# Group-norm statistics split by channel half: separate input loads, records, PSUM banks and inverse deviations, with the LoRA product reordered

A Trainium2 kernel in raw Bass, reviewed for correctness before it was run.

## The reference

~~~python
import numpy as np
import jax
import jax.numpy as jnp
def _softmax(x, axis=-1):
    return jax.nn.softmax(x, axis=axis)
def _gelu(x):
    return jax.nn.gelu(x, approximate=True)
def _silu(x):
    return jax.nn.silu(x)
def _sigmoid(x):
    return jax.nn.sigmoid(x)
def _layernorm(x, axis=-1, eps=1e-05):
    m = jnp.mean(x, axis=axis, keepdims=True)
    v = jnp.var(x, axis=axis, keepdims=True)
    return (x - m) / jnp.sqrt(v + eps)
def _scatter_add(tgt, idx, src, axis=0):
    return tgt.at[idx].add(src)
def _segment_sum(src, seg, n):
    return jax.ops.segment_sum(src, seg, n)
kernel_name = 'mk_conv_preact_d2_conv_nhwc768_r4_aff2fd'
def setup_inputs(seed: int=0):
    np.random.seed(seed)
    _w = jnp.asarray
    def _rec_inputs():
        import jax
        import jax.numpy as jnp
        _gk = jax.random.key(seed)
        x = -0.0005963 + 1.001 * jax.random.normal(jax.random.fold_in(_gk, 1), (1, 16, 16, 192), jnp.float32)
        return x
    x = _rec_inputs()
    def _L0_conv_setup():
        import jax, jax.numpy as jnp
        import numpy as np
        B, H, W = (1, 16, 16)
        NUM_HEADS, KEY_DIM = (12, 16)
        C = NUM_HEADS * KEY_DIM
        def get_rel_pos(q_size, k_size, rel_pos):
            coords = jnp.arange(q_size)[:, None] - jnp.arange(k_size)[None, :] + (k_size - 1)
            return rel_pos[coords]
        key = jax.random.key(seed)
        ks = jax.random.split(key, 11)
        s = 0.02
        return {'x': jax.random.normal(ks[0], (B, H, W, C), jnp.float32), 'wq': jax.random.normal(ks[1], (C, C), jnp.float32) * s, 'bq': jnp.zeros((C,), jnp.float32), 'wk': jax.random.normal(ks[2], (C, C), jnp.float32) * s, 'bk': jnp.zeros((C,), jnp.float32), 'wv': jax.random.normal(ks[3], (C, C), jnp.float32) * s, 'bv': jnp.zeros((C,), jnp.float32), 'wo': jax.random.normal(ks[4], (C, C), jnp.float32) * s, 'bo': jnp.zeros((C,), jnp.float32), 'rel_pos_h': jax.random.normal(ks[5], (2 * H - 1, KEY_DIM), jnp.float32) * s, 'rel_pos_w': jax.random.normal(ks[6], (2 * W - 1, KEY_DIM), jnp.float32) * s}
    _L0_conv_all = _L0_conv_setup()
    _L0_conv_in = {k: v for k, v in _L0_conv_all.items() if k in ('wq', 'bq', 'wk', 'bk', 'wv', 'bv', 'wo', 'bo', 'rel_pos_h', 'rel_pos_w')}
    del _L0_conv_all
    def _L1_conv_setup():
        import jax, jax.numpy as jnp
        import numpy as np
        DIM = 192
        NUM_HEADS = 12
        HEAD_DIM = DIM // NUM_HEADS
        H = W = 16
        RANK = 4
        LORA_SCALING = 1.0 / RANK
        def _get_rel_pos(size, rel_pos):
            coords = jnp.arange(size)[:, None] - jnp.arange(size)[None, :] + (size - 1)
            return rel_pos[coords]
        key = jax.random.key(seed)
        ks = jax.random.split(key, 11)
        s = 0.02
        return {'x': jax.random.normal(ks[0], (1, H, W, DIM), dtype=jnp.float32), 'W_qkv': jax.random.normal(ks[1], (3 * DIM, DIM), dtype=jnp.float32) * s, 'b_qkv': jax.random.normal(ks[2], (3 * DIM,), dtype=jnp.float32) * s, 'A_q': jax.random.normal(ks[3], (RANK, DIM), dtype=jnp.float32) * s, 'B_q': jax.random.normal(ks[4], (DIM, RANK), dtype=jnp.float32) * s, 'A_v': jax.random.normal(ks[5], (RANK, DIM), dtype=jnp.float32) * s, 'B_v': jax.random.normal(ks[6], (DIM, RANK), dtype=jnp.float32) * s, 'rel_h': jax.random.normal(ks[7], (2 * H - 1, HEAD_DIM), dtype=jnp.float32) * s, 'rel_w': jax.random.normal(ks[8], (2 * W - 1, HEAD_DIM), dtype=jnp.float32) * s, 'W_proj': jax.random.normal(ks[9], (DIM, DIM), dtype=jnp.float32) * s, 'b_proj': jax.random.normal(ks[10], (DIM,), dtype=jnp.float32) * s}
    _L1_conv_all = _L1_conv_setup()
    _L1_conv_in = {k: v for k, v in _L1_conv_all.items() if k in ('W_qkv', 'b_qkv', 'A_q', 'B_q', 'A_v', 'B_v', 'rel_h', 'rel_w', 'W_proj', 'b_proj')}
    del _L1_conv_all
    return {'x': x, 'L0_conv_wq': _L0_conv_in['wq'], 'L0_conv_bq': _L0_conv_in['bq'], 'L0_conv_wk': _L0_conv_in['wk'], 'L0_conv_bk': _L0_conv_in['bk'], 'L0_conv_wv': _L0_conv_in['wv'], 'L0_conv_bv': _L0_conv_in['bv'], 'L0_conv_wo': _L0_conv_in['wo'], 'L0_conv_bo': _L0_conv_in['bo'], 'L0_conv_rel_pos_h': _L0_conv_in['rel_pos_h'], 'L0_conv_rel_pos_w': _L0_conv_in['rel_pos_w'], 'L1_conv_W_qkv': _L1_conv_in['W_qkv'], 'L1_conv_b_qkv': _L1_conv_in['b_qkv'], 'L1_conv_A_q': _L1_conv_in['A_q'], 'L1_conv_B_q': _L1_conv_in['B_q'], 'L1_conv_A_v': _L1_conv_in['A_v'], 'L1_conv_B_v': _L1_conv_in['B_v'], 'L1_conv_rel_h': _L1_conv_in['rel_h'], 'L1_conv_rel_w': _L1_conv_in['rel_w'], 'L1_conv_W_proj': _L1_conv_in['W_proj'], 'L1_conv_b_proj': _L1_conv_in['b_proj']}
def reference(x, L0_conv_wq, L0_conv_bq, L0_conv_wk, L0_conv_bk, L0_conv_wv, L0_conv_bv, L0_conv_wo, L0_conv_bo, L0_conv_rel_pos_h, L0_conv_rel_pos_w, L1_conv_W_qkv, L1_conv_b_qkv, L1_conv_A_q, L1_conv_B_q, L1_conv_A_v, L1_conv_B_v, L1_conv_rel_h, L1_conv_rel_w, L1_conv_W_proj, L1_conv_b_proj):
    import jax
    import jax.numpy as jnp
    def _L0_conv_ref(x, wq, bq, wk, bk, wv, bv, wo, bo, rel_pos_h, rel_pos_w):
        import jax, jax.numpy as jnp
        import numpy as np
        B, H, W = (1, 16, 16)
        NUM_HEADS, KEY_DIM = (12, 16)
        C = NUM_HEADS * KEY_DIM
        def get_rel_pos(q_size, k_size, rel_pos):
            coords = jnp.arange(q_size)[:, None] - jnp.arange(k_size)[None, :] + (k_size - 1)
            return rel_pos[coords]
        Bn, Hh, Ww, Cc = x.shape
        nh, kd = (NUM_HEADS, KEY_DIM)
        scale = kd ** 0.5
        def proj_heads(w, b):
            y = x @ w + b
            y = y.reshape(Bn, Hh * Ww, nh, kd).transpose(0, 2, 1, 3)
            return y.reshape(Bn * nh, Hh * Ww, kd)
        q = proj_heads(wq, bq)
        k = proj_heads(wk, bk)
        v = proj_heads(wv, bv)
        attn = jnp.einsum('bqd,bkd->bqk', q * scale, k)
        Rh = get_rel_pos(Hh, Hh, rel_pos_h)
        Rw = get_rel_pos(Ww, Ww, rel_pos_w)
        rq = q.reshape(Bn * nh, Hh, Ww, kd)
        rel_h = jnp.einsum('bhwc,hkc->bhwk', rq, Rh)
        rel_w = jnp.einsum('bhwc,wkc->bhwk', rq, Rw)
        attn = attn.reshape(Bn * nh, Hh, Ww, Hh, Ww) + rel_h[..., :, None] + rel_w[..., None, :]
        attn = jax.nn.softmax(attn.reshape(Bn * nh, Hh * Ww, Hh * Ww), axis=-1)
        out = attn @ v
        out = out.reshape(Bn, nh, Hh, Ww, kd).transpose(0, 2, 3, 1, 4).reshape(Bn, Hh, Ww, Cc)
        return out @ wo + bo
    def _L1_conv_ref(x, W_qkv, b_qkv, A_q, B_q, A_v, B_v, rel_h, rel_w, W_proj, b_proj):
        import jax, jax.numpy as jnp
        import numpy as np
        DIM = 192
        NUM_HEADS = 12
        HEAD_DIM = DIM // NUM_HEADS
        H = W = 16
        RANK = 4
        LORA_SCALING = 1.0 / RANK
        def _get_rel_pos(size, rel_pos):
            coords = jnp.arange(size)[:, None] - jnp.arange(size)[None, :] + (size - 1)
            return rel_pos[coords]
        B, h, w, dim = x.shape
        nh, hd = (NUM_HEADS, HEAD_DIM)
        scale = hd ** (-0.5)
        n = h * w
        xf = x.reshape(B, n, dim)
        qkv = xf @ W_qkv.T + b_qkv
        dq = xf @ A_q.T @ B_q.T * LORA_SCALING
        dv = xf @ A_v.T @ B_v.T * LORA_SCALING
        qkv = qkv.at[..., :dim].add(dq).at[..., 2 * dim:].add(dv)
        qkv = qkv.reshape(B, n, 3, nh, hd).transpose(2, 0, 3, 1, 4).reshape(3, B * nh, n, hd)
        q, k, v = (qkv[0], qkv[1], qkv[2])
        attn = q * scale @ jnp.swapaxes(k, -2, -1)
        Rh = _get_rel_pos(h, rel_h)
        Rw = _get_rel_pos(w, rel_w)
        r_q = q.reshape(B * nh, h, w, hd)
        bias_h = jnp.einsum('bhwc,hkc->bhwk', r_q, Rh)
        bias_w = jnp.einsum('bhwc,wkc->bhwk', r_q, Rw)
        attn = (attn.reshape(B * nh, h, w, h, w) + bias_h[:, :, :, :, None] + bias_w[:, :, :, None, :]).reshape(B * nh, n, n)
        attn = jax.nn.softmax(attn, axis=-1)
        out = (attn @ v).reshape(B, nh, h, w, hd).transpose(0, 2, 3, 1, 4).reshape(B, h, w, dim)
        return out @ W_proj.T + b_proj
    def _gn(v, G=32, eps=1e-05):
        B_, H_, W_, C_ = v.shape
        g = v.reshape(B_, H_, W_, G, C_ // G)
        m = jnp.mean(g, axis=(1, 2, 4), keepdims=True)
        s = jnp.var(g, axis=(1, 2, 4), keepdims=True)
        return ((g - m) / jnp.sqrt(s + eps)).reshape(v.shape)
    def _ln_c(v, eps=1e-06):
        m = jnp.mean(v, axis=-1, keepdims=True)
        s = jnp.var(v, axis=-1, keepdims=True)
        return (v - m) / jnp.sqrt(s + eps)
    def _ln_t(v, eps=1e-05):
        m = jnp.mean(v, axis=-1, keepdims=True)
        s = jnp.var(v, axis=-1, keepdims=True)
        return (v - m) / jnp.sqrt(s + eps)
    def _to_tokens(v):
        B_, H_, W_, C_ = v.shape
        return v.reshape(B_, H_ * W_, C_)
    def _from_tokens(t, like):
        return t.reshape(like.shape)
    x = x + _L0_conv_ref(_gn(x), L0_conv_wq, L0_conv_bq, L0_conv_wk, L0_conv_bk, L0_conv_wv, L0_conv_bv, L0_conv_wo, L0_conv_bo, L0_conv_rel_pos_h, L0_conv_rel_pos_w)
    x = x + _L1_conv_ref(_gn(x), L1_conv_W_qkv, L1_conv_b_qkv, L1_conv_A_q, L1_conv_B_q, L1_conv_A_v, L1_conv_B_v, L1_conv_rel_h, L1_conv_rel_w, L1_conv_W_proj, L1_conv_b_proj)
    return x
_drawn_inputs = setup_inputs
def setup_inputs(seed=0):
    import zlib
    import numpy as np
    out = dict(_drawn_inputs(seed))
    spreads = {'L0_conv_bq': (0.0, 0.8),
     'L0_conv_bk': (0.0, 0.8),
     'L0_conv_bv': (0.0, 0.297),
     'L0_conv_bo': (0.0, 0.1)}
    factors = {'L0_conv_wq': 4.806,
     'L0_conv_wk': 4.626,
     'L0_conv_wv': 4.274,
     'L0_conv_rel_pos_h': 8.0,
     'L0_conv_rel_pos_w': 8.0,
     'L1_conv_W_qkv': 6.584,
     'L1_conv_b_qkv': 8.0,
     'L1_conv_A_q': 8.0,
     'L1_conv_B_q': 8.0,
     'L1_conv_A_v': 8.0,
     'L1_conv_B_v': 8.0,
     'L1_conv_rel_h': 8.0,
     'L1_conv_rel_w': 8.0,
     'L1_conv_W_proj': 5.146,
     'L1_conv_b_proj': 2.79}
    for name, (base, spread) in spreads.items():
        noise = np.random.default_rng([zlib.crc32(name.encode()), seed]).standard_normal(out[name].shape)
        drawn = base * np.exp(spread * noise) if base else spread * noise
        out[name] = jnp.asarray(drawn.astype(out[name].dtype))
    for name, factor in factors.items():
        out[name] = (out[name] * factor).astype(out[name].dtype)
    return out
~~~

## The kernel before

This version passed the check below.

~~~python
from contextlib import ExitStack
import concourse.bass as bass
from concourse import mybir
F32 = mybir.dt.float32
F32R = mybir.dt.float32r
ALU = mybir.AluOpType
ACT = mybir.ActivationFunctionType
AX = mybir.AxisListType
LAYERS = 2
P = 128
HW = 16
T = HW * HW
TT = T // P
C = 192
CH = 96
NC = C // CH
NH = 12
D = C // NH
G4 = 4
NG = NH // G4
PAIRS = NH // 2
GROUP = C // 32
R = 2 * HW - 1
RANK = 4
EPS = 1e-5
SCALE = [float(D) ** 0.5, float(D) ** -0.5]
LORA_SCALE = 1.0 / RANK
VW = 32
def attention_layers(nc, x, w_in0, w_out0, w_in1, w_out1, lora, rel, out):
    ctx = ExitStack()
    with ctx:
        def sb(name, shape, dt=F32):
            return ctx.enter_context(nc.sbuf_tensor(name, shape, dt))
        def sem(name):
            return ctx.enter_context(nc.semaphore(name))
        ident = sb("ident", [P, P])
        ident_r = sb("ident_r", [P, P], F32R)
        busy = sb("busy", [P, P], mybir.dt.bfloat16)
        group = sb("group", [CH, CH])
        member = sb("member", [CH, GROUP])
        warm = sb("warm", [1, 1])
        pow_exp = sb("pow_exp", [CH, NC])
        onehot = sb("onehot", [P, HW, HW])
        head_mask = sb("head_mask", [P, G4])
        pick_q = sb("pick_q", [P, G4, 64], F32R)
        pick_k = sb("pick_k", [P, G4, 64], F32R)
        pick_rh = sb("pick_rh", [P, G4, 64], F32R)
        pick_rl = sb("pick_rl", [P, G4, 64], F32R)
        ones4_raw = sb("ones4_raw", [P, 2, P])
        ones4 = sb("ones4", [P, 2, P], F32R)
        win = [sb(f"win{l}", [CH + 1, NC, 3 * C]) for l in range(LAYERS)]
        wout = [sb(f"wout{l}", [P, 2, C]) for l in range(LAYERS)]
        lora_ab = sb("lora_ab", [RANK, 4, C])
        lora_rows = sb("lora_rows", [P, 4, C])
        rel_raw = sb("rel_raw", [P, LAYERS, 2 * R])
        rel_hi = sb("rel_hi", [P, LAYERS, 2 * R], F32R)
        rel_lo = sb("rel_lo", [P, LAYERS, 2 * R], F32R)
        table = [sb(f"table{l}", [P, 2, 2, R, G4], F32R) for l in range(LAYERS)]
        xt = [sb(f"xt{l}", [CH, NC, T]) for l in range(LAYERS)]
        stats = sb("stats", [CH, LAYERS, NC, 6])
        spread = sb("spread", [CH, NC, GROUP, 6])
        eps_records = sb("eps_records", [CH, NC, GROUP, 6])
        mv = sb("mv", [CH, LAYERS, NC, 2])
        rstd = sb("rstd", [CH, LAYERS, NC])
        xn = sb("xn", [CH + 1, NC, T])
        zq = sb("zq", [P, NG, T], F32R)
        zk = sb("zk", [P, NG, T], F32R)
        va = sb("va", [P, TT, NH, VW])
        rr_hi = sb("rr_hi", [P, NG, T], F32R)
        rr_lo = sb("rr_lo", [P, NG, T], F32R)
        qs = sb("qs", [P, NH, T], F32R)
        ks = sb("ks", [P, NH, T], F32R)
        nm = sb("nm", [P, PAIRS, 2, TT])
        nmhl = sb("nmhl", [P, PAIRS, TT, 2, 2], F32R)
        nmt = sb("nmt", [P, PAIRS, T], F32R)
        pt = sb("pt", [P, PAIRS, 2, TT, T])
        ot = sb("ot", [P, NG, T])
        rinv = sb("rinv", [P, NG, TT, G4])
        on = sb("on", [P, TT, C])
        ont = sb("ont", [P, 2, T])
        res = sb("res", [P, TT, C])
        ps = ctx.enter_context(nc.psum_tensor("ps", [P, 8, 512], F32))
        ld_x, ld_rel, ld_lora, stored = (sem(n) for n in ("ld_x", "ld_rel", "ld_lora", "stored"))
        ld_win = [sem(f"ld_win{l}") for l in range(LAYERS)]
        ld_wout = [sem(f"ld_wout{l}") for l in range(LAYERS)]
        zeroed, made_ident, made_group, made_ones4, made_ones, made_va = (sem(n) for n in (
            "zeroed", "made_ident", "made_group", "made_ones4", "made_ones", "made_va"))
        made_member, made_mask, made_pick = (sem(n) for n in ("made_member", "made_mask", "made_pick"))
        pick_zero, made_keys, made_ident_r, made_busy = (sem(n) for n in (
            "pick_zero", "made_keys", "made_ident_r", "made_busy"))
        (gn_ps, qk_ps, v_ps, rel_ps, k_ps, q_ps, r_ps, s_ps, st_ps, nmt_ps, o_ps, oq_ps, ont_ps,
         y_ps, lora_ps) = (sem(n) for n in (
            "gn_ps", "qk_ps", "v_ps", "rel_ps", "k_ps", "q_ps", "r_ps", "s_ps", "st_ps", "nmt_ps",
            "o_ps", "oq_ps", "ont_ps", "y_ps", "lora_ps"))
        (warmed, xt_sb, relhi_sb, z_hi, rr_hi_sb, moved_act, nmt_sb, p_sb, ont_sb,
         ot_act, res_act) = (sem(n) for n in (
            "warmed", "xt_sb", "relhi_sb", "z_hi", "rr_hi_sb", "moved_act", "nmt_sb", "p_sb",
            "ont_sb", "ot_act", "res_act"))
        (rello_sb, tab_sb, bn, spread_sb, mv_sb, xn_sb, z_lo, v_sb, rr_lo_sb, moved_dve,
         max_sb, nm_hi, nm_lo, ot_sb, ri_sb, on_sb, wl_sb, res_dve) = (sem(n) for n in (
            "rello_sb", "tab_sb", "bn", "spread_sb", "mv_sb", "xn_sb", "z_lo", "v_sb",
            "rr_lo_sb", "moved_dve", "max_sb", "nm_hi", "nm_lo", "ot_sb", "ri_sb", "on_sb",
            "wl_sb", "res_dve"))
        rstd_sb = sem("rstd_sb")
        nmt_zero, lora_zero, lora_sb = sem("nmt_zero"), sem("lora_zero"), sem("lora_sb")
        X_BANK = [3, 4]
        GN_BANK = 6
        V_BANK = [3, 0]
        REL_BANK = 4
        K_BANK, Q_BANK, R_BANK = [0, 1, 2], [3, 5, 2], [4, 6, 7]
        S_BANK = [0, 1]
        ST_BANK = [3, 5]
        O_BANK, NM_BANK = [2, 2, 1], 7
        ONT_BANK = [7, 2]
        Y_BANK = 3
        LORA_BANK = [0, 7]
        ACT_MOVES = [("k", 0, 0), ("k", 1, 0), ("k", 1, 1), ("k", 2, 0), ("k", 2, 1),
                     ("q", 0, 0), ("r", 0, 0), ("q", 1, 0), ("q", 1, 1), ("r", 1, 0), ("r", 1, 1),
                     ("r", 2, 0), ("r", 2, 1), ("q", 2, 0), ("q", 2, 1)]
        DVE_MOVES = [("k", 0, 1), ("q", 0, 1), ("r", 0, 1)]
        BUSY_WITH_MAXIMA = [8, 5]
        BUSY_AT_START = 33
        BUSY_BEFORE_RECORDS, BUSY_BEFORE_QK = [0, 8], [18, 2]
        ON_ROWS = [P, C - P]
        out_tokens = out.rearrange("b h w c -> (b h w) c").rearrange("(t p) c -> p t c", p=P)
        block = ctx.enter_context(nc.Block())
        @block.sync
        def _(sp):
            sp.dma_start(xt[0][:, :, :], x.rearrange("(k p) t -> p k t", p=CH)).then_inc(ld_x, 16)
            for l, (w_in, w_out) in enumerate(((w_in0, w_out0), (w_in1, w_out1))):
                for ic in range(NC):
                    sp.dma_start(win[l][0:CH, ic, :], w_in[ic * CH:(ic + 1) * CH, :]).then_inc(ld_win[l], 16)
                sp.dma_start(win[l][CH:CH + 1, 0, :], w_in[C:C + 1, :]).then_inc(ld_win[l], 16)
                if l == 0:
                    sp.dma_start(rel_raw[:, :, :], rel).then_inc(ld_rel, 16)
                    sp.dma_start(lora_ab[:, :, :], lora).then_inc(ld_lora, 16)
                sp.dma_start(wout[l][:, 0, :], w_out[0:P, :]).then_inc(ld_wout[l], 16)
                sp.dma_start(wout[l][0:C - P, 1, :], w_out[P:C, :]).then_inc(ld_wout[l], 16)
                sp.dma_start(wout[l][C - P:C - P + 1, 1, :], w_out[C:C + 1, :]).then_inc(ld_wout[l], 16)
            sp.wait_ge(res_act, 1)
            sp.wait_ge(res_dve, 1)
            sp.dma_start(out_tokens, res[:, :, :]).then_inc(stored, 16)
            sp.wait_ge(stored, 16)
        def rel_src(which, half):
            v = ps[0:64, REL_BANK + 2 * which + half, 0:8 * NG * HW]
            if which == 0:
                return v.rearrange("p (h g w) -> p g h w", g=NG, w=HW)
            return v.rearrange("p (w g h) -> p g h w", g=NG, h=HW)
        def rel_dst(tile, which, half):
            v = tile[64 * which:64 * which + 64, :, :].rearrange("p g (h w) -> p g h w", w=HW)
            return v[:, :, 8 * half:8 * half + 8, :] if which == 0 else v[:, :, :, 8 * half:8 * half + 8]
        def chunk_rows(which, g):
            m = 64 * (g + NG * which)
            return ps[m % P:m % P + 64, m // P, 0:T]
        def move_args(l, move):
            kind, g, odd = move
            bank, tile, r, done = {"k": (K_BANK, ks, 0, k_ps), "q": (Q_BANK, qs, 0, q_ps),
                                   "r": (R_BANK, qs, 64, r_ps)}[kind]
            return (tile[r:r + 64, G4 * g + odd:G4 * g + odd + 3:2, :],
                    ps[64 * odd:64 * odd + 64, bank[g], :].rearrange("p (u t) -> p u t", t=T),
                    done, NG * l + g + 1)
        @block.gpsimd
        def _(pool):
            def inverse_deviation(l):
                pool.wait_ge(mv_sb, NC * l + NC)
                pool.tensor_tensor(rstd[:, l, :], mv[:, l, :, 1], pow_exp[:, :],
                                   ALU.pow).then_inc(rstd_sb, 1)
            pool.memset(ident[:, :], 0.0).then_inc(zeroed, 1)
            pool.wait_ge(zeroed, 1)
            pool.affine_select(out=ident[:, :], in_=ident[:, :], compare_op=ALU.not_equal, fill=1.0,
                               base=0, pattern=[[-1, P]], channel_multiplier=1).then_inc(made_ident, 1)
            pool.memset(group[:, :], 1.0).then_inc(zeroed, 1)
            pool.wait_ge(zeroed, 2)
            gv = group[:, :].rearrange("p (g k) -> p g k", k=GROUP)
            pool.affine_select(out=gv, in_=gv, compare_op=ALU.is_ge, fill=0.0, base=0,
                               pattern=[[-GROUP, CH // GROUP], [0, GROUP]],
                               channel_multiplier=1).then_inc(zeroed, 1)
            pool.wait_ge(zeroed, 3)
            pool.affine_select(out=gv, in_=gv, compare_op=ALU.is_ge, fill=0.0, base=GROUP - 1,
                               pattern=[[GROUP, CH // GROUP], [0, GROUP]],
                               channel_multiplier=-1).then_inc(made_group, 1)
            pool.memset(pow_exp[:, :], -0.5).then_inc(zeroed, 1)
            pool.memset(onehot[:, :, :], 0.0).then_inc(zeroed, 1)
            for n, steps in enumerate(([-1, 0], [0, -1], [-1, 0], [0, -1])):
                pool.wait_ge(zeroed, 5 + n)
                pool.affine_select(out=onehot[:, :, :], in_=onehot[:, :, :], compare_op=ALU.not_equal,
                                   fill=1.0, base=-(64 + D * n), pattern=[[s_, HW] for s_ in steps],
                                   channel_multiplier=1).then_inc(zeroed, 1)
            inverse_deviation(0)
            pool.wait_ge(xn_sb, NC)
            pool.memset(va[:, :, :, D:VW], 0.0).then_inc(zeroed, 1)
            pool.memset(ones4_raw[:, :, :], 1.0).then_inc(zeroed, 1)
            pool.wait_ge(zeroed, 11)
            pool.memset(va[:, :, :, D:D + 1], 1.0).then_inc(made_va, 1)
            pool.affine_select(out=ones4_raw[:, :, :], in_=ones4_raw[:, :, :],
                               compare_op=ALU.is_ge, fill=0.0, base=0, pattern=[[-2, 2], [0, P]],
                               channel_multiplier=1).then_inc(zeroed, 1)
            pool.wait_ge(zeroed, 12)
            pool.affine_select(out=ones4[:, :, :], in_=ones4_raw[:, :, :],
                               compare_op=ALU.is_ge, fill=0.0, base=1, pattern=[[2, 2], [0, P]],
                               channel_multiplier=-1).then_inc(made_ones4, 1)
            pool.memset(nmt[:, :, :].bitcast(F32), 0.0).then_inc(nmt_zero, 1)
            pool.memset(lora_rows[:, :, :], 0.0).then_inc(lora_zero, 1)
            pool.wait_ge(lora_zero, 1)
            pool.wait_ge(ld_lora, 16)
            pool.tensor_copy(lora_rows[0:RANK, :, :], lora_ab[:, :, :]).then_inc(lora_sb, 1)
            pool.wait_ge(lora_sb, 1)
            def split_maxima(l, p):
                by_tile = nm[:, p, :, :].rearrange("p a t -> p t a")
                pool.wait_ge(max_sb, NH * l + 2 * p + 2)
                pool.tensor_copy(nmhl[:, p, :, :, 0], by_tile).then_inc(nm_hi, 1)
                pool.wait_ge(nm_hi, PAIRS * l + p + 1)
                pool.tensor_tensor(nmhl[:, p, :, :, 1], by_tile, nmhl[:, p, :, :, 0].bitcast(F32),
                                   ALU.subtract).then_inc(nm_lo, 1)
            for p in range(PAIRS):
                split_maxima(0, p)
            inverse_deviation(1)
            for p in range(PAIRS):
                split_maxima(1, p)
        @block.scalar
        def _(act):
            def copy(dst, src, scale=1.0):
                return act.activation(dst, src, ACT.Copy, scale=scale)
            def layer_input():
                for ic in range(NC):
                    act.wait_ge(bn, NC + ic + 1)
                    copy(xt[1][:, ic, :], ps[0:CH, X_BANK[ic], 0:T]).then_inc(xt_sb, 1)
            act.activation(warm[:, :], nc.const_aps.scalar_like(0.0, warm[:, :]), ACT.Exp).then_inc(warmed, 1)
            act.wait_ge(made_ident, 1)
            by_head = ident[:, :].rearrange("p (s j c) -> p j s c", s=2, j=G4)
            by_pos = ident[:, :].rearrange("p (k j) -> p j k", j=G4)
            copy(ident_r[:, :], ident[:, :]).then_inc(made_ident_r, 1)
            for n in range(2):
                copy(pick_k[:, :, :].rearrange("p j (s r c) -> p r j s c", s=2, r=2)[:, n],
                     by_head).then_inc(made_pick, 1)
            act.wait_ge(ld_rel, 16)
            for l in range(LAYERS):
                copy(rel_hi[:, l, :], rel_raw[:, l, :], scale=1.0 / SCALE[l]).then_inc(relhi_sb, 1)
            for n in range(2):
                copy(pick_q[:, :, :].rearrange("p j (r s c) -> p r j s c", s=2, r=2)[:, n],
                     by_head).then_inc(made_pick, 1)
            copy(pick_rh[:, :, 0:32], by_pos).then_inc(made_pick, 1)
            copy(pick_rl[:, :, 32:64], by_pos).then_inc(made_pick, 1)
            def key_onehots(n):
                act.wait_ge(zeroed, 9)
                copy(ks[64:P, 3 * n:3 * n + 3, :], onehot[64:P, :, :].rearrange("p a b -> p (a b)")
                     .unsqueeze(1).to_broadcast([64, 3, T])).then_inc(made_keys, 1)
            def move(l, n):
                dst, src, done, count = move_args(l, ACT_MOVES[n])
                act.wait_ge(done, count)
                copy(dst, src).then_inc(moved_act, 1)
            def max_rows(l, p):
                if l == 0 and p == 0:
                    act.wait_ge(nmt_zero, 1)
                act.wait_ge(nmt_ps, PAIRS * l + p + 1)
                copy(nmt[0:4, p, :], ps[0:4, NM_BANK, 0:T]).then_inc(nmt_sb, 1)
            def probabilities(l, p):
                act.wait_ge(st_ps, PAIRS * l + p + 1)
                act.activation(pt[:, p, :, :, :].rearrange("p a k t -> p a (k t)"),
                               ps[:, ST_BANK[p % 2]:ST_BANK[p % 2] + 2, :], ACT.Exp,
                               scale=SCALE[l]).then_inc(p_sb, 1)
            for l in range(LAYERS):
                if l == 0:
                    for n in range(3):
                        key_onehots(n)
                else:
                    layer_input()
                for which in range(2):
                    for g in range(NG):
                        act.wait_ge(qk_ps, 3 * l + (64 * (g + NG * which)) // P + 1)
                        copy((zq, zk)[which][0:64, g, :], chunk_rows(which, g)).then_inc(z_hi, 1)
                    if l == 0 and which == 1:
                        key_onehots(3)
                for which in range(2):
                    for half in range(2):
                        act.wait_ge(rel_ps, 4 * l + 2 * which + half + 1)
                        copy(rel_dst(rr_hi, which, half), rel_src(which, half)).then_inc(rr_hi_sb, 1)
                    if which == 0:
                        for n in range(3):
                            move(l, n)
                for n in range(3, 13):
                    move(l, n)
                max_rows(l, 0)
                for n in range(13, 15):
                    move(l, n)
                for p in range(PAIRS):
                    probabilities(l, p)
                    if p == 0:
                        max_rows(l, 1)
                    if p + 2 < PAIRS:
                        max_rows(l, p + 2)
                act.wait_ge(o_ps, NG * l + 3)
                copy(ot[:, 2, :], ps[:, O_BANK[2], 0:T]).then_inc(ot_act, 1)
                for kc in range(2):
                    act.wait_ge(ont_ps, 2 * l + kc + 1)
                    copy(ont[0:ON_ROWS[kc], kc, :],
                         ps[0:ON_ROWS[kc], ONT_BANK[kc], 0:T]).then_inc(ont_sb, 1)
            act.wait_ge(y_ps, NC + 1)
            copy(res[:, 0, :], ps[:, Y_BANK, 0:C]).then_inc(res_act, 1)
        @block.vector
        def _(dve):
            dve.memset(busy[:, :], 0.0).then_inc(made_busy, 1)
            dve.memset(xn[CH:CH + 1, 0, :], 1.0).then_inc(made_ones, 1)
            dve.memset(ont[C - P:C - P + 1, 1, :], 1.0).then_inc(made_ones, 1)
            dve.memset(pick_rh[:, :, 32:64].bitcast(F32), 0.0).then_inc(pick_zero, 1)
            dve.memset(pick_rl[:, :, 0:32].bitcast(F32), 0.0).then_inc(pick_zero, 1)
            dve.wait_ge(made_ident, 1)
            dve.tensor_reduce(head_mask[:, :], ident[:, :].rearrange("p (s j c) -> p j s c", s=2, j=G4),
                              AX.XY, ALU.add).then_inc(made_mask, 1)
            dve.tensor_reduce(member[:, :], ident[0:CH, 0:CH].rearrange("p (g k) -> p k g", k=GROUP),
                              AX.X, ALU.add).then_inc(made_member, 1)
            dve.memset(eps_records[:, :, :, :], 0.0).then_inc(made_member, 1)
            dve.wait_ge(made_member, 2)
            dve.tensor_scalar(eps_records[:, :, :, 2:6:3],
                              member[:, :].unsqueeze(1).unsqueeze(3).to_broadcast([CH, NC, GROUP, 2]),
                              EPS * T / 2, None, ALU.mult).then_inc(made_member, 1)
            def move(l, n):
                dst, src, done, count = move_args(l, DVE_MOVES[n])
                dve.wait_ge(done, count)
                dve.tensor_copy(dst, src).then_inc(moved_dve, 1)
            def normalise(l, g):
                dve.wait_ge(oq_ps, NG * l + g + 1)
                q = ps[:, O_BANK[g], T:2 * T].rearrange("p (t j d) -> p t j d", t=TT, j=G4)
                dve.reciprocal(rinv[:, g, :, :], q[:, :, :, D]).then_inc(ri_sb, 1)
                dve.wait_ge(ri_sb, NG * l + g + 1)
                dve.tensor_tensor(
                    on[:, :, 64 * g:64 * g + 64].rearrange("p t (j d) -> p t j d", d=D), q[:, :, :, 0:D],
                    rinv[:, g, :, :].unsqueeze(3).to_broadcast([P, TT, G4, D]), ALU.mult).then_inc(on_sb, 1)
            def maxima(l, p):
                for a in range(2):
                    dve.wait_ge(s_ps, NH * l + 2 * p + a + 1)
                    dve.tensor_reduce(nm[:, p, a, :], ps[:, S_BANK[a], :].rearrange("p (t k) -> p t k", k=T),
                                      AX.X, ALU.max, negate=True).then_inc(max_sb, 1)
            def out_columns(l, g):
                dve.wait_ge(o_ps, NG * l + g + 1)
                dve.tensor_copy(ot[:, g, :], ps[:, O_BANK[g], 0:T]).then_inc(ot_sb, 1)
            def values(l, t):
                dve.wait_ge(v_ps, TT * l + t + 1)
                dve.tensor_copy(va[:, t, :, 0:D], ps[:, V_BANK[t], 0:C].rearrange("p (h d) -> p h d", d=D)
                                ).then_inc(v_sb, 1)
            def lora(s):
                dve.wait_ge(ld_win[1], 48)
                dve.wait_ge(lora_ps, s + 1)
                cols = win[1][0:CH, :, 2 * s * C:(2 * s + 1) * C]
                dve.scalar_tensor_tensor(
                    out=cols, in0=ps[0:CH, LORA_BANK[s], 0:2 * C].rearrange("p (k n) -> p k n", k=NC),
                    scalar=LORA_SCALE, in1=cols, op0=ALU.mult, op1=ALU.add).then_inc(wl_sb, 1)
            for l in range(LAYERS):
                for ic in range(NC):
                    if l == 0:
                        dve.wait_ge(ld_x, 16)
                        source = xt[0][:, ic, :]
                    else:
                        dve.wait_ge(y_ps, ic + 1)
                        source = ps[0:CH, X_BANK[ic], 0:T]
                    dve.bn_stats(stats[:, l, ic, :], source).then_inc(bn, 1)
                dve.wait_ge(bn, NC * l + NC)
                dve.tensor_tensor(spread[:, :, :, :],
                                  stats[:, l, :, :].unsqueeze(2).to_broadcast([CH, NC, GROUP, 6]),
                                  member[:, :].unsqueeze(1).unsqueeze(3).to_broadcast([CH, NC, GROUP, 6]),
                                  ALU.mult).then_inc(spread_sb, 1)
                dve.wait_ge(gn_ps, l + 1)
                for ic in range(NC):
                    dve.bn_aggr(mv[:, l, ic, :], ps[0:CH, GN_BANK, 6 * GROUP * ic:6 * GROUP * (ic + 1)]
                                ).then_inc(mv_sb, 1)
                dve.wait_ge(mv_sb, NC * l + NC)
                if l == 1:
                    lora(0)
                    dve.wait_ge(xt_sb, NC)
                dve.wait_ge(rstd_sb, l + 1)
                for ic in range(NC):
                    dve.tensor_scalar(xn[0:CH, ic, :], xt[l][:, ic, :], mv[:, l, ic, 0:1],
                                      rstd[:, l, ic:ic + 1], ALU.subtract, ALU.mult).then_inc(xn_sb, 1)
                if l == 1:
                    lora(1)
                if l == 0:
                    dve.wait_ge(relhi_sb, LAYERS)
                    for k in range(LAYERS):
                        dve.scalar_tensor_tensor(out=rel_lo[:, k, :], in0=rel_raw[:, k, :],
                                                 scalar=1.0 / SCALE[k], in1=rel_hi[:, k, :].bitcast(F32),
                                                 op0=ALU.mult, op1=ALU.subtract).then_inc(rello_sb, 1)
                    dve.wait_ge(made_mask, 1)
                    for k in range(LAYERS):
                        dve.wait_ge(rello_sb, k + 1)
                        for part, half in enumerate((rel_hi, rel_lo)):
                            dve.tensor_tensor(
                                table[k][:, part, :, :, :].rearrange("p s r j -> p (s r) j"),
                                half[:, k, :].bitcast(F32).unsqueeze(2).to_broadcast([P, 2 * R, G4]),
                                head_mask[:, :].unsqueeze(1).to_broadcast([P, 2 * R, G4]),
                                ALU.mult).then_inc(tab_sb, 1)
                for which in range(2):
                    for g in range(NG):
                        z = (zq, zk)[which]
                        dve.wait_ge(z_hi, 6 * l + NG * which + g + 1)
                        dve.tensor_tensor(z[64:P, g, :], chunk_rows(which, g), z[0:64, g, :].bitcast(F32),
                                          ALU.subtract).then_inc(z_lo, 1)
                values(l, 0)
                for which in range(2):
                    for half in range(2):
                        n = 4 * l + 2 * which + half + 1
                        dve.wait_ge(rr_hi_sb, n)
                        dve.tensor_tensor(rel_dst(rr_lo, which, half), rel_src(which, half),
                                          rel_dst(rr_hi, which, half).bitcast(F32),
                                          ALU.subtract).then_inc(rr_lo_sb, 1)
                    if which == 0:
                        move(l, 0)
                move(l, 1)
                values(l, 1)
                move(l, 2)
                for p in range(PAIRS):
                    maxima(l, p)
                out_columns(l, 0)
                normalise(l, 0)
                out_columns(l, 1)
                normalise(l, 1)
                normalise(l, 2)
            dve.wait_ge(y_ps, NC + 2)
            dve.tensor_copy(res[:, 1, :], ps[:, Y_BANK + 1, 0:C]).then_inc(res_dve, 1)
        @block.tensor
        def _(pe):
            mm = pe.matmul
            def keep_busy(n, bank=5):
                for _ in range(n):
                    mm(ps[:, bank, 0:P], busy[:, :], busy[:, :], start=True, stop=True)
            pe.wait_ge(made_busy, 1)
            keep_busy(BUSY_AT_START)
            def group_records(l):
                records = ps[0:CH, GN_BANK, 0:NC * GROUP * 6]
                pe.wait_ge(made_group, 1)
                pe.wait_ge(made_member, 3)
                mm(records, group[:, :], eps_records[:, :, :, :].rearrange("p i k s -> p (i k s)"),
                   start=True, stop=False)
                pe.wait_ge(spread_sb, l + 1)
                mm(records, group[:, :], spread[:, :, :, :].rearrange("p i k s -> p (i k s)"),
                   start=False, stop=True).then_inc(gn_ps, 1)
            def moved(l, *moves):
                for engine_moves, signal in ((ACT_MOVES, moved_act), (DVE_MOVES, moved_dve)):
                    last = max((engine_moves.index(m) + 1 for m in moves if m in engine_moves), default=0)
                    if last:
                        pe.wait_ge(signal, len(engine_moves) * l + last)
            def both(kind, g):
                return (kind, g, 0), (kind, g, 1)
            def key_rows(l, g):
                if g == 0:
                    pe.wait_ge(made_pick, 2)
                    pe.wait_ge(z_lo, 6 * l + 6)
                for u in range(2):
                    last = mm(ps[:, K_BANK[g], u * T:(u + 1) * T],
                              pick_k[:, 2 * u:2 * u + 2, :].rearrange("p j n -> p (j n)"), zk[:, g, :],
                              start=True, stop=True)
                last.then_inc(k_ps, 1)
            def query_rows(l, g):
                if g == 0:
                    pe.wait_ge(made_pick, 6)
                    pe.wait_ge(v_sb, TT * l + 1)
                elif g == 1:
                    pe.wait_ge(rr_lo_sb, 4 * l + 4)
                else:
                    moved(l, *both("k", 2))
                for u in range(2):
                    last = mm(ps[:, Q_BANK[g], u * T:(u + 1) * T],
                              pick_q[:, 2 * u:2 * u + 2, :].rearrange("p j n -> p (j n)"), zq[:, g, :],
                              start=True, stop=True)
                last.then_inc(q_ps, 1)
            def relative_rows(l, g):
                pe.wait_ge(pick_zero, 2)
                if g > 0:
                    pe.wait_ge(rr_lo_sb, 4 * l + 4)
                else:
                    pe.wait_ge(rr_lo_sb, 4 * l + 1)
                for part, (pick, rr, split) in enumerate(((pick_rh, rr_hi, rr_hi_sb), (pick_rl, rr_lo, rr_lo_sb))):
                    pe.wait_ge(split, 4 * l + 4)
                    for u in range(2):
                        last = mm(ps[:, R_BANK[g], u * T:(u + 1) * T],
                                  pick[:, 2 * u:2 * u + 2, :].rearrange("p j n -> p (j n)"), rr[:, g, :],
                                  start=(part == 0 and u == 0), stop=(part == 1), skip_group_check=True)
                last.then_inc(r_ps, 1)
            def scores(l, p, heads=(0, 1)):
                if p == 0 and 0 in heads:
                    pe.wait_ge(made_keys, 4)
                    moved(l, *(m for g in range(NG) for m in both("k", g)))
                    pe.wait_ge(v_sb, TT * l + 2)
                moved(l, *both("q", p // 2), *both("r", p // 2))
                for a in heads:
                    if p >= 1:
                        pe.wait_ge(max_sb, NH * l + 2 * p + a - 1)
                    for t in range(TT):
                        last = mm(ps[:, S_BANK[a], t * T:(t + 1) * T],
                                  qs[:, 2 * p + a, t * P:(t + 1) * P], ks[:, 2 * p + a, :],
                                  start=True, stop=True)
                    last.then_inc(s_ps, 1)
            def scores_t(l, p):
                if p == 0:
                    moved(l, *both("q", 0), *both("r", 0))
                elif p == 1:
                    moved(l, *both("q", 1), *both("r", 1))
                else:
                    pe.wait_ge(p_sb, PAIRS * l + p - 1)
                for a in range(2):
                    for t in range(TT):
                        mm(ps[:, ST_BANK[p % 2] + a, t * T:(t + 1) * T],
                           ks[:, 2 * p + a, t * P:(t + 1) * P], qs[:, 2 * p + a, :],
                           start=(t == 0), stop=False, skip_group_check=True)
            def turn_max(l, p):
                if p == 0:
                    pe.wait_ge(made_ident_r, 1)
                    moved(l, *both("r", 2))
                else:
                    pe.wait_ge(nmt_sb, PAIRS * l + p)
                pe.wait_ge(nm_lo, PAIRS * l + p + 1)
                for t in range(TT):
                    last = mm(ps[0:4, NM_BANK, t * P:(t + 1) * P],
                              nmhl[:, p, t, :, :].rearrange("p a s -> p (a s)"), ident_r[:, :],
                              start=True, stop=True)
                last.then_inc(nmt_ps, 1)
            def add_max(l, p):
                if l == 0 and p == 0:
                    pe.wait_ge(made_ones4, 1)
                pe.wait_ge(nmt_sb, PAIRS * l + p + 1)
                for a in range(2):
                    last = mm(ps[:, ST_BANK[p % 2] + a, :].rearrange("k (t q) -> k t q", q=T), ones4[:, a, :],
                              nmt[:, p, :].unsqueeze(1).to_broadcast([P, TT, T]),
                              start=False, stop=True, skip_group_check=True)
                last.then_inc(st_ps, 1)
            def probs_v(l, g):
                if g == 0:
                    moved(l, *both("q", 2))
                    pe.wait_ge(v_sb, TT * l + 2)
                    pe.wait_ge(made_va, 1)
                elif g == 1:
                    pe.wait_ge(on_sb, NG * l + 1)
                else:
                    pe.wait_ge(max_sb, NH * l + NH)
                pe.wait_ge(p_sb, PAIRS * l + 2 * g + 2)
                for t in range(TT):
                    for j in range(G4):
                        last = mm(ps[32 * j:32 * j + 32, O_BANK[g], 0:T], va[:, t, G4 * g + j, :],
                                  pt[:, 2 * g + j // 2, j % 2, t, :], start=(t == 0), stop=(t == TT - 1))
                last.then_inc(o_ps, 1)
            def turn_out(l, g):
                if g < 2:
                    pe.wait_ge(ot_sb, 2 * l + g + 1)
                else:
                    pe.wait_ge(ot_act, l + 1)
                for t in range(TT):
                    last = pe.transpose(ps[:, O_BANK[g], T + t * P:T + (t + 1) * P],
                                        ot[:, g, t * P:(t + 1) * P], ident[:, :])
                last.then_inc(oq_ps, 1)
            def turn_on(l, kc):
                pe.wait_ge(on_sb, NG * l + 2 + kc)
                for t in range(TT):
                    last = pe.transpose(ps[0:ON_ROWS[kc], ONT_BANK[kc], t * P:(t + 1) * P],
                                        on[:, t, kc * P:kc * P + ON_ROWS[kc]], ident[:, :])
                last.then_inc(ont_ps, 1)
            def residual(l, m):
                pe.wait_ge(p_sb, PAIRS * l + PAIRS - 1)
                if l == 0:
                    mm(ps[0:CH, Y_BANK + m, 0:T], ident[0:CH, 0:CH], xt[0][:, m, :], start=True,
                       stop=False, skip_group_check=True)
                else:
                    pe.wait_ge(xt_sb, NC)
                    for ic in range(NC):
                        mm(ps[:, Y_BANK + m, ic * CH:(ic + 1) * CH], xt[1][:, ic, m * P:(m + 1) * P],
                           ident[0:CH, 0:CH], start=(ic == 0), stop=False, is_transpose=True,
                           skip_group_check=True)
            def output_product(l, kc, m):
                k = ON_ROWS[kc] + kc
                if l == 0:
                    return mm(ps[0:CH, Y_BANK + m, 0:T], wout[0][0:k, kc, m * CH:(m + 1) * CH],
                              ont[0:k, kc, :], start=False, stop=(kc == 1), skip_group_check=True)
                return mm(ps[:, Y_BANK + m, 0:C], ont[0:k, kc, m * P:(m + 1) * P],
                          wout[1][0:k, kc, :], start=False, stop=(kc == 1), skip_group_check=True)
            def lora_columns(s):
                pe.wait_ge(lora_sb, 1)
                for ic in range(NC):
                    last = mm(ps[0:CH, LORA_BANK[s], ic * C:(ic + 1) * C],
                              lora_rows[:, s, ic * CH:(ic + 1) * CH], lora_rows[:, 2 + s, :],
                              start=True, stop=True)
                last.then_inc(lora_ps, 1)
            def values(l, t):
                if t == 1:
                    moved(l, *both("k", 0))
                for ic in range(NC):
                    rows = CH + 1 - ic
                    last = mm(ps[:, V_BANK[t], 0:C], xn[0:rows, ic, t * P:(t + 1) * P],
                              win[l][0:rows, ic, 2 * C:3 * C], start=(ic == 0), stop=(ic == 1))
                last.then_inc(v_ps, 1)
            for l in range(LAYERS):
                keep_busy(BUSY_BEFORE_RECORDS[l])
                group_records(l)
                if l == 1:
                    lora_columns(0)
                    lora_columns(1)
                keep_busy(BUSY_BEFORE_QK[l])
                pe.wait_ge(xn_sb, 2 * l + 1)
                pe.wait_ge(made_ones, 2)
                pe.wait_ge(ld_win[l], 48)
                if l == 1:
                    pe.wait_ge(wl_sb, 1)
                for ic, m in ((0, 0), (0, 1), (1, 0), (1, 1), (0, 2), (1, 2)):
                    if (ic, m) == (1, 0):
                        pe.wait_ge(xn_sb, 2 * l + 2)
                    rows = CH + 1 - ic
                    last = mm(ps[:, m, 0:T], win[l][0:rows, ic, m * P:(m + 1) * P], xn[0:rows, ic, :],
                              start=(ic == 0), stop=(ic == 1))
                    if ic == 1:
                        last.then_inc(qk_ps, 1)
                if l == 1:
                    pe.wait_ge(wl_sb, 2)
                values(l, 0)
                if l == 0:
                    pe.wait_ge(tab_sb, 4)
                pe.wait_ge(z_lo, 6 * l + NG)
                for which in range(2):
                    for i in range(HW):
                        if which == 0:
                            moving = zq[:, :, i * HW:(i + 1) * HW]
                        else:
                            moving = zq[:, :, :].rearrange("p g (h w) -> p g h w", w=HW)[:, :, :, i]
                        b, c = REL_BANK + 2 * which + i // 8, (i % 8) * NG * HW
                        for part in range(2):
                            last = mm(ps[0:64, b, c:c + NG * HW],
                                      table[l][:, part, which, HW - 1 - i:2 * HW - 1 - i, :].rearrange(
                                          "p r j -> p (r j)"), moving, start=(part == 0), stop=(part == 1))
                        if i % 8 == 7:
                            last.then_inc(rel_ps, 1)
                    if which == 0:
                        key_rows(l, 0)
                        key_rows(l, 1)
                key_rows(l, 2)
                query_rows(l, 0)
                values(l, 1)
                relative_rows(l, 0)
                query_rows(l, 1)
                relative_rows(l, 1)
                relative_rows(l, 2)
                query_rows(l, 2)
                scores(l, 0)
                scores_t(l, 0)
                scores(l, 1)
                scores_t(l, 1)
                turn_max(l, 0)
                scores(l, 2)
                add_max(l, 0)
                turn_max(l, 1)
                moved(l, *both("q", 2))
                keep_busy(BUSY_WITH_MAXIMA[0], bank=O_BANK[0])
                for p in range(PAIRS):
                    if 0 < p and p + 1 < PAIRS:
                        scores_t(l, p + 1)
                    if p + 3 < PAIRS:
                        scores(l, p + 3)
                    if p == 0:
                        keep_busy(BUSY_WITH_MAXIMA[1], bank=O_BANK[0])
                    if p + 2 < PAIRS:
                        turn_max(l, p + 2)
                    if p + 1 < PAIRS:
                        add_max(l, p + 1)
                    if p in (2, 4):
                        probs_v(l, p // 2 - 1)
                    if p in (3, 5):
                        turn_out(l, (p - 3) // 2)
                probs_v(l, 2)
                residual(l, 0)
                turn_out(l, 2)
                turn_on(l, 0)
                residual(l, 1)
                turn_on(l, 1)
                pe.wait_ge(ld_wout[l], 48)
                pe.wait_ge(ont_sb, 2 * l + 1)
                for m in range(2):
                    output_product(l, 0, m)
                pe.wait_ge(ont_sb, 2 * l + 2)
                for m in range(2):
                    output_product(l, 1, m).then_inc(y_ps, 1)
def kernel(**inputs):
    import numpy as _np
    import concourse.bacc as _bacc
    from concourse import mybir as _mybir
    from concourse.bass_utils import run_bass_kernel_spmd as _run
    nc = _bacc.Bacc("TRN2", target_bir_lowering=False, num_devices=1)
    w = {name: _np.asarray(a) for name, a in inputs.items()}
    def with_bias(row, weights, bias):
        return _np.insert(weights, row, bias, axis=0)
    def columns(rel):
        return _np.tile(rel[::-1].T, (P // D, 1))
    packed = {
        "x": w["x"].reshape(T, C).T,
        "w_in0": with_bias(C, _np.concatenate([w[f"L0_conv_w{n}"] for n in "qkv"], axis=1),
                           _np.concatenate([w[f"L0_conv_b{n}"] for n in "qkv"])),
        "w_out0": with_bias(C, w["L0_conv_wo"], w["L0_conv_bo"]),
        "w_in1": with_bias(C, w["L1_conv_W_qkv"].T, w["L1_conv_b_qkv"]),
        "w_out1": with_bias(C, w["L1_conv_W_proj"].T, w["L1_conv_b_proj"]),
        "lora": _np.stack([w["L1_conv_A_q"], w["L1_conv_A_v"], w["L1_conv_B_q"].T, w["L1_conv_B_v"].T], axis=1),
        "rel": _np.concatenate([columns(w[n]) for n in ("L0_conv_rel_pos_h", "L0_conv_rel_pos_w",
                                                        "L1_conv_rel_h", "L1_conv_rel_w")], axis=1)
        .reshape(P, LAYERS, 2 * R),
    }
    arrays, args = {}, []
    for name, a in packed.items():
        a = _np.ascontiguousarray(a)
        arrays[f"in_{name}_dram"] = a
        args.append(nc.dram_tensor(f"in_{name}_dram", a.shape, _mybir.dt.from_np(a.dtype), kind="ExternalInput").ap())
    args.append(nc.dram_tensor("out_0_dram", (1, HW, HW, C), F32, kind="ExternalOutput").ap())
    attention_layers(nc, *args)
    r = _run(nc, [arrays], core_ids=[0])
    return r.results[0]["out_0_dram"]
~~~

## The change

The change pipelines the group normalisation over the two 96-channel halves, so that each half's statistics, spread, group-sum matmul, aggregation and inverse deviation start when that half is ready. The input arrives in two DMAs and the vector engine begins `bn_stats` on the first half while the second is still loading. Each half's records get their own PSUM bank, so one half can be read while the other is accumulated. In layer 1 the first LoRA product moves ahead of the records and fills tensor-engine time that dummy matmuls used to fill.

~~~diff
--- before.py
+++ after.py
@@ -103,9 +103,9 @@
             "wl_sb", "res_dve"))
         rstd_sb = sem("rstd_sb")
         nmt_zero, lora_zero, lora_sb = sem("nmt_zero"), sem("lora_zero"), sem("lora_sb")
         X_BANK = [3, 4]
-        GN_BANK = 6
+        GN_BANK = [6, 1]
         V_BANK = [3, 0]
         REL_BANK = 4
         K_BANK, Q_BANK, R_BANK = [0, 1, 2], [3, 5, 2], [4, 6, 7]
         S_BANK = [0, 1]
@@ -119,15 +119,16 @@
                      ("r", 2, 0), ("r", 2, 1), ("q", 2, 0), ("q", 2, 1)]
         DVE_MOVES = [("k", 0, 1), ("q", 0, 1), ("r", 0, 1)]
         BUSY_WITH_MAXIMA = [8, 5]
         BUSY_AT_START = 33
-        BUSY_BEFORE_RECORDS, BUSY_BEFORE_QK = [0, 8], [18, 2]
+        BUSY_BEFORE_RECORDS, BUSY_BEFORE_QK = [0, 0], [14, 2]
         ON_ROWS = [P, C - P]
         out_tokens = out.rearrange("b h w c -> (b h w) c").rearrange("(t p) c -> p t c", p=P)
         block = ctx.enter_context(nc.Block())
         @block.sync
         def _(sp):
-            sp.dma_start(xt[0][:, :, :], x.rearrange("(k p) t -> p k t", p=CH)).then_inc(ld_x, 16)
+            for ic in range(NC):
+                sp.dma_start(xt[0][:, ic, :], x[ic * CH:(ic + 1) * CH, :]).then_inc(ld_x, 16)
             for l, (w_in, w_out) in enumerate(((w_in0, w_out0), (w_in1, w_out1))):
                 for ic in range(NC):
                     sp.dma_start(win[l][0:CH, ic, :], w_in[ic * CH:(ic + 1) * CH, :]).then_inc(ld_win[l], 16)
                 sp.dma_start(win[l][CH:CH + 1, 0, :], w_in[C:C + 1, :]).then_inc(ld_win[l], 16)
@@ -161,11 +162,12 @@
                     done, NG * l + g + 1)
         @block.gpsimd
         def _(pool):
             def inverse_deviation(l):
-                pool.wait_ge(mv_sb, NC * l + NC)
-                pool.tensor_tensor(rstd[:, l, :], mv[:, l, :, 1], pow_exp[:, :],
-                                   ALU.pow).then_inc(rstd_sb, 1)
+                for ic in range(NC):
+                    pool.wait_ge(mv_sb, NC * l + ic + 1)
+                    pool.tensor_tensor(rstd[:, l, ic:ic + 1], mv[:, l, ic, 1:2], pow_exp[:, ic:ic + 1],
+                                       ALU.pow).then_inc(rstd_sb, 1)
             pool.memset(ident[:, :], 0.0).then_inc(zeroed, 1)
             pool.wait_ge(zeroed, 1)
             pool.affine_select(out=ident[:, :], in_=ident[:, :], compare_op=ALU.not_equal, fill=1.0,
                                base=0, pattern=[[-1, P]], channel_multiplier=1).then_inc(made_ident, 1)
@@ -347,29 +349,30 @@
                     scalar=LORA_SCALE, in1=cols, op0=ALU.mult, op1=ALU.add).then_inc(wl_sb, 1)
             for l in range(LAYERS):
                 for ic in range(NC):
                     if l == 0:
-                        dve.wait_ge(ld_x, 16)
+                        dve.wait_ge(ld_x, 16 * (ic + 1))
                         source = xt[0][:, ic, :]
                     else:
                         dve.wait_ge(y_ps, ic + 1)
                         source = ps[0:CH, X_BANK[ic], 0:T]
                     dve.bn_stats(stats[:, l, ic, :], source).then_inc(bn, 1)
-                dve.wait_ge(bn, NC * l + NC)
-                dve.tensor_tensor(spread[:, :, :, :],
-                                  stats[:, l, :, :].unsqueeze(2).to_broadcast([CH, NC, GROUP, 6]),
-                                  member[:, :].unsqueeze(1).unsqueeze(3).to_broadcast([CH, NC, GROUP, 6]),
-                                  ALU.mult).then_inc(spread_sb, 1)
-                dve.wait_ge(gn_ps, l + 1)
-                for ic in range(NC):
-                    dve.bn_aggr(mv[:, l, ic, :], ps[0:CH, GN_BANK, 6 * GROUP * ic:6 * GROUP * (ic + 1)]
-                                ).then_inc(mv_sb, 1)
+                    if l == 0 and ic == 0:
+                        dve.wait_ge(made_member, 1)
+                    dve.wait_ge(bn, NC * l + ic + 1)
+                    dve.tensor_tensor(spread[:, ic, :, :],
+                                      stats[:, l, ic, :].unsqueeze(1).to_broadcast([CH, GROUP, 6]),
+                                      member[:, :].unsqueeze(2).to_broadcast([CH, GROUP, 6]),
+                                      ALU.mult).then_inc(spread_sb, 1)
+                for ic in range(NC):
+                    dve.wait_ge(gn_ps, NC * l + ic + 1)
+                    dve.bn_aggr(mv[:, l, ic, :], ps[0:CH, GN_BANK[ic], 0:6 * GROUP]).then_inc(mv_sb, 1)
                 dve.wait_ge(mv_sb, NC * l + NC)
                 if l == 1:
                     lora(0)
                     dve.wait_ge(xt_sb, NC)
-                dve.wait_ge(rstd_sb, l + 1)
-                for ic in range(NC):
+                for ic in range(NC):
+                    dve.wait_ge(rstd_sb, NC * l + ic + 1)
                     dve.tensor_scalar(xn[0:CH, ic, :], xt[l][:, ic, :], mv[:, l, ic, 0:1],
                                       rstd[:, l, ic:ic + 1], ALU.subtract, ALU.mult).then_inc(xn_sb, 1)
                 if l == 1:
                     lora(1)
@@ -424,16 +427,17 @@
                     mm(ps[:, bank, 0:P], busy[:, :], busy[:, :], start=True, stop=True)
             pe.wait_ge(made_busy, 1)
             keep_busy(BUSY_AT_START)
             def group_records(l):
-                records = ps[0:CH, GN_BANK, 0:NC * GROUP * 6]
                 pe.wait_ge(made_group, 1)
                 pe.wait_ge(made_member, 3)
-                mm(records, group[:, :], eps_records[:, :, :, :].rearrange("p i k s -> p (i k s)"),
-                   start=True, stop=False)
-                pe.wait_ge(spread_sb, l + 1)
-                mm(records, group[:, :], spread[:, :, :, :].rearrange("p i k s -> p (i k s)"),
-                   start=False, stop=True).then_inc(gn_ps, 1)
+                for ic in range(NC):
+                    records = ps[0:CH, GN_BANK[ic], 0:GROUP * 6]
+                    mm(records, group[:, :], eps_records[:, ic, :, :].rearrange("p k s -> p (k s)"),
+                       start=True, stop=False)
+                    pe.wait_ge(spread_sb, NC * l + ic + 1)
+                    mm(records, group[:, :], spread[:, ic, :, :].rearrange("p k s -> p (k s)"),
+                       start=False, stop=True).then_inc(gn_ps, 1)
             def moved(l, *moves):
                 for engine_moves, signal in ((ACT_MOVES, moved_act), (DVE_MOVES, moved_dve)):
                     last = max((engine_moves.index(m) + 1 for m in moves if m in engine_moves), default=0)
                     if last:
@@ -586,11 +590,12 @@
                               win[l][0:rows, ic, 2 * C:3 * C], start=(ic == 0), stop=(ic == 1))
                 last.then_inc(v_ps, 1)
             for l in range(LAYERS):
                 keep_busy(BUSY_BEFORE_RECORDS[l])
+                if l == 1:
+                    lora_columns(0)
                 group_records(l)
                 if l == 1:
-                    lora_columns(0)
                     lora_columns(1)
                 keep_busy(BUSY_BEFORE_QK[l])
                 pe.wait_ge(xn_sb, 2 * l + 1)
                 pe.wait_ge(made_ones, 2)
~~~

## The check

The check is the build for the chip, then a run in the instruction-level simulator with its race detector on. The run must end, and the outputs must be finite and agree with the reference within bounds. The ways it can end:

A. it passes
B. a data race: two accesses to the same memory (SBUF, PSUM or DRAM) that nothing orders, a PSUM bank conflict among them
C. a semaphore race: a wait that different increments can meet, or an increment or clear that is not ordered with a wait and can change what the wait sees
D. deadlock or hang: instructions wait on each other for ever, whether the build finds the cycle, the simulator stops, or the run times out
E. NaN or inf turns up in an output or on the way
F. wrong values: finite, but they differ from the reference by more than the check allows
G. a read of memory that was never written or still holds another tile's data, or an access out of bounds
H. the build refuses the kernel: no space, an operand or instruction that the hardware rules do not allow, or a check of the builder such as low-precision accumulation
I. the chip stops the program with an error

## The review, before the run

**Input load, `ld_x`.** This place deserves the least trust. Before, one DMA raised `ld_x` by 16 and one wait asked for 16. Now the loop issues two DMAs back to back from the sync queue, both with `.then_inc(ld_x, 16)`, and nothing waits between them. The vector engine asks for `dve.wait_ge(ld_x, 16 * (ic + 1))`, so 16 and then 32.

The second wait is the full total and is sound. The first is an intermediate value with two DMAs in flight.

The Trainium skill's page "DMA: Bandwidth & Descriptors" says that a DMA's 16 is made of separate increments from engines that finish independently. It also says that two in-flight DMAs on one semaphore can fill each other's count. Each half has 96 partitions, so k = 16. If 12 engines have finished half 0 and 4 have finished half 1, the count is 16 and four engines' share of `xt[0][:, 0, :]` has not landed. `bn_stats` for `ic == 0` would then read it.

Being on one queue does not repair this, since the page says completion is not FIFO per issuing engine. No later line closes it before the first `bn_stats`. Every other DMA wait asks for a full total: `ld_win[l]` 48 from three DMAs, `ld_wout[l]` 48 from three, `ld_rel`, `ld_lora` and `stored` 16 from one each. A semaphore per half would settle the matter.

**Counts.**
- `spread_sb`: 2 increments per layer; the tensor engine waits for `NC * l + ic + 1`. Agrees.
- `gn_ps`: 2 per layer; the vector engine waits for 1, 2, then 3, 4. Agrees.
- `rstd_sb`: 2 per layer from gpsimd; waits are 1 to 4. Agrees.
- `mv_sb`: still 2 per layer. gpsimd waits for each half, the vector engine for both.
- `made_member`: all three increments come from the vector engine. The new wait for 1 is covered by the earlier wait for 2.

**Bank 1 as `GN_BANK[1]`.** In layer 0 it is unused before the records. In layer 1 the previous users are `O_BANK[2]` and its transposes. ACT's copy is closed by `ot_act` in `turn_out(0, 2)`. The reads in `normalise(0, 2)` are closed by `on_sb >= 3` in `turn_on(0, 1)`. The following QK matmul with `m == 1` overwrites the bank after `xn_sb >= 2*l + 1`. The vector engine writes `xn` only after `mv_sb` covers both `bn_aggr` reads. Safe.

**Bank 6 and accumulation flags.** Each half opens and closes its own group in its own bank, so no `start=True` clears the other's written-bits. `bn_aggr` on bank 6 may overlap the matmul into bank 1, but the banks differ.

**LoRA moved earlier.** `lora_columns(0)` writes bank 0. Its last readers in layer 0 are the maxima, closed by `max_sb >= NH` in `probs_v(0, 2)`. `lora(0)` reads it before `wl_sb >= 1`, which precedes the QK matmuls. Bank 7 is closed by `ont_sb`. Safe.

**Buffers used again.** `spread` is rewritten in layer 1 after the vector engine has seen `gn_ps` 1 and 2, so the layer 0 matmuls have read it. Within a layer the halves of `spread`, `mv`, `rstd` and `xn` are disjoint bytes.

**Deadlock.** The vector engine needs `gn_ps`; the tensor engine needs `spread_sb`, which is raised earlier in the vector stream. gpsimd needs `mv_sb` and then raises `rstd_sb`. The early LoRA matmul needs `lora_sb`, which gpsimd raises long before layer 1. No cycle.

**Shapes and numerics.** The new spread operands are all `[CH, GROUP, 6]`, the records are 36 columns, and the power operands are `[CH, 1]`. The epsilon records and formula are unchanged. The two slices of `x` cover the same 192 rows as the former rearranged load.

The remaining doubt is whether the detector treats same-queue DMA completions as ordered. If it does, everything else holds.

A 17%, B 6%, C 70%, D 2%, E 1%, F 1%, G 1%, H 2%, I 0%
Forecast: C

## The result

The version failed with a semaphore race.

~~~text
SemaphoreRace: DVE (I-375) waits for semaphore $100 ld_x >= 16, which can be met by SP (I-52) (incremented it to 16) and also by SP (I-53) (incremented it to 32): on hardware the wait may pass after either.
~~~

## The repair

A later version passed the same check. Against the failing version:

~~~diff
--- before.py
+++ after.py
@@ -80,7 +80,8 @@
         ont = sb("ont", [P, 2, T])
         res = sb("res", [P, TT, C])
         ps = ctx.enter_context(nc.psum_tensor("ps", [P, 8, 512], F32))
-        ld_x, ld_rel, ld_lora, stored = (sem(n) for n in ("ld_x", "ld_rel", "ld_lora", "stored"))
+        ld_rel, ld_lora, stored = (sem(n) for n in ("ld_rel", "ld_lora", "stored"))
+        ld_x = [sem(f"ld_x{ic}") for ic in range(NC)]
         ld_win = [sem(f"ld_win{l}") for l in range(LAYERS)]
         ld_wout = [sem(f"ld_wout{l}") for l in range(LAYERS)]
         zeroed, made_ident, made_group, made_ones4, made_ones, made_va = (sem(n) for n in (
@@ -127,7 +128,7 @@
         @block.sync
         def _(sp):
             for ic in range(NC):
-                sp.dma_start(xt[0][:, ic, :], x[ic * CH:(ic + 1) * CH, :]).then_inc(ld_x, 16)
+                sp.dma_start(xt[0][:, ic, :], x[ic * CH:(ic + 1) * CH, :]).then_inc(ld_x[ic], 16)
             for l, (w_in, w_out) in enumerate(((w_in0, w_out0), (w_in1, w_out1))):
                 for ic in range(NC):
                     sp.dma_start(win[l][0:CH, ic, :], w_in[ic * CH:(ic + 1) * CH, :]).then_inc(ld_win[l], 16)
@@ -350,7 +351,7 @@
             for l in range(LAYERS):
                 for ic in range(NC):
                     if l == 0:
-                        dve.wait_ge(ld_x, 16 * (ic + 1))
+                        dve.wait_ge(ld_x[ic], 16)
                         source = xt[0][:, ic, :]
                     else:
                         dve.wait_ge(y_ps, ic + 1)
~~~

## Why

**The fault.** The change replaced one load of `x` with two. The sync queue now runs `sp.dma_start(xt[0][:, ic, :], x[ic * CH:(ic + 1) * CH, :]).then_inc(ld_x, 16)` for `ic` 0 and 1, and nothing stands between the two DMAs. The vector engine changed its wait from `dve.wait_ge(ld_x, 16)` to `dve.wait_ge(ld_x, 16 * (ic + 1))`, so it asks for 16 in the first trip and 32 in the second. It reads `xt[0][:, ic, :]` after each wait.

**How the message arises.** Only those two DMAs raise `ld_x`, so the total is 32. The only wait for 16 is the trip `l == 0`, `ic == 0`, which is the tool's DVE (I-375). SP (I-52), "incremented it to 16", is therefore the load of half 0. SP (I-53), "incremented it to 32", is the load of half 1.

Program order on the sync queue fixes when the two DMAs are issued, not when they complete. The increment that meets `>= 16` may therefore come from either DMA. The wait is meant to say that half 0 has landed, but it only says that 16 increments have arrived.

The wait for 32 has no such ambiguity, because it needs every increment of both DMAs. The version before the change had one DMA, and its wait in both trips asked for that DMA's full 16, so the question could not arise.

**The repair.** It makes one semaphore per half with `ld_x = [sem(f"ld_x{ic}") for ic in range(NC)]`. The DMA of half `ic` now increments `ld_x[ic]`, and the vector engine waits with `dve.wait_ge(ld_x[ic], 16)`. Each semaphore receives 16 from exactly one DMA, and each wait asks for all 16. The load of half 1 can no longer contribute to the wait for half 0.

This is a cure and not only a silenced check, because the wait now stands for the data that is read next. It also keeps the purpose of the change: statistics on half 0 may still begin while half 1 is loading. The lines of the repair are the two that declare the semaphores, the DMA's `then_inc` and the wait. All belong to this one fix.

**What has nothing to do with it.** The repair leaves these parts of the change as they were:
- `GN_BANK = [6, 1]` and the two record groups;
- the per-half `spread_sb`, `gn_ps` and `rstd_sb` counts;
- the split `inverse_deviation`;
- the earlier `lora_columns(0)` and the smaller busy counts.

The repaired version passed the whole check with them in place.

Other loads share a semaphore among several DMAs, such as `ld_win[l]` with three. They are waited for only at the full total of 48, and the check accepted them.

**Alternatives, not run.** Waiting for 32 before the first `bn_stats` should also remove the ambiguity, at the cost of the overlap. So should a wait on the sync queue between the two loads, which would make the loads serial.

**Not settled.** The message shows an ambiguous wait; it does not show a read of stale bytes. Whether the failing version's numbers would have agreed with the reference in the simulator is not shown.

## On a chip

It can do harm on a chip: the Trainium skill's page "DMA: Bandwidth & Descriptors" says that the engines of a DMA add to the semaphore one by one, and that on trn2 two in-flight DMAs sharing a semaphore let a wait pass while partitions of the earlier one were still stale. Here `bn_stats` could then read old bytes of `xt[0][:, 0, :]`, and the wrong mean and variance would go on into `xn`. This rests on that page and the code; no run on a chip is shown.

## The review in hindsight

The review forecast C and named the wait that the tool reported.

The deciding step was to sort the two waits by kind. It found that 32 "is the full total and is sound", and that 16 "is an intermediate value with two DMAs in flight". It then worked the case out with numbers: 12 increments from half 0 and 4 from half 1 also make 16. It closed the obvious excuse by noting that completion is not FIFO per issuing engine.

The contrast with `ld_win[l]` and `ld_wout[l]`, which are waited for only at 48, showed that sharing a semaphore was not the fault in itself. The partial wait was. The remedy it suggested, "A semaphore per half", is the repair that passed. The counts and bank orders that it called safe were left unchanged by that repair, and the check accepted them.

The doubt it kept, whether the detector treats same-queue completions as ordered, is answered by the message for this wait: it does not.

## What to carry to other kernels

When one load is split into several so that work can start on the first piece, look at the semaphore as well as at the addresses. With several DMAs in flight on one semaphore, only a wait for their full total says that the data has landed; a wait for a part of the total can be met by the wrong DMA, even from a single queue. Give each piece that is waited for separately its own semaphore, and keep sharing for groups that are awaited as a whole.
